# A change to a kernel

A Trainium2 kernel in Tile for eight cores. Each change is traced through the code before it is run; then its result is given, and at the end why.

## The inputs

From the reference program:

~~~python
kernel_name = 'mk_vit_tower_cls_d1_tok_img256_r4_722f26'
~~~

The reference program's inputs, by name, type and shape, before any split over the cores:

~~~text
x: bfloat16 [4, 64, 128, 64]
cls_tok: bfloat16 [1, 1, 64]
L0_tok_W: bfloat16 [64, 1152]
L0_attn_Wq: bfloat16 [64, 64]
L0_attn_bq: bfloat16 [64]
L0_attn_Wk: bfloat16 [64, 64]
L0_attn_bk: bfloat16 [64]
L0_attn_Wv: bfloat16 [64, 64]
L0_attn_bv: bfloat16 [64]
L0_attn_beta: bfloat16 [2]
L0_ffn_Wg: bfloat16 [64, 8]
L0_ffn_bg: bfloat16 [8]
L0_ffn_W1: bfloat16 [8, 64, 256]
L0_ffn_b1: bfloat16 [8, 256]
L0_ffn_W2: bfloat16 [8, 256, 64]
L0_ffn_b2: bfloat16 [8, 64]
~~~

## The kernel

This version passes the check below. Lines that stand in the diff are not repeated here, as marked.

~~~python
import math
import ml_dtypes
import numpy as np
import concourse.bass as bass
import concourse.tile as tile
from concourse import mybir
BF = mybir.dt.bfloat16
F32 = mybir.dt.float32
ALU = mybir.AluOpType
ACT = mybir.ActivationFunctionType
# ... lines 11 to 43 stand in the diff
    pos = np.asarray(pos, np.float64)
    r = [np.full(pos.shape, first)]
# ... lines 46 to 167 stand in the diff
        dve.memset(ones1[:], 1.0)
# ... lines 169 to 357 stand in the diff
            mv = sb.tile([128, 3, 2], F32, name=f"mv{hf}")
            for i, k in enumerate(tiles):
                dve.scalar_tensor_tensor(h2[:, k, :], o[:, i, 0:64], rinv[:, i:i + 1], hres[:, k, :],
                                         ALU.mult, ALU.add)
# ... lines 362 to 369 stand in the diff
                dve.tensor_scalar(xn2[:, i, :], h2[:, k, :], mv[:, i, 0:1], rs[:, i:i + 1], ALU.subtract, ALU.mult)
                if i < 2:
# ... lines 372 to 384 stand in the diff
                m = 1 if i == 2 else 128
                pe.matmul(lg[0:m, i * 8:i * 8 + 8], lhsT=lh, rhs=wg[:], start=True, stop=True)
            lgv = lg[:, 0:n * 8].rearrange("p (n e) -> p n e", e=8)
            m8 = sb.tile([128, 3, 8], F32, name=f"m8{hf}")
            for i in range(n):
                dve.max(m8[:, i, :], lg[:, i * 8:i * 8 + 8])
            sm = sb.tile([128, 3], F32, name=f"sm{hf}")
            dve.tensor_tensor(sm[:, 0:n], m8[:, 0:n, 0], m8[:, 0:n, 1], ALU.add)
            dd = sb.tile([128, 3, 8], F32, name=f"dd{hf}")
            dve.scalar_tensor_tensor(dd[:, 0:n], sm[:, 0:n].unsqueeze(2).to_broadcast([128, n, 8]), -0.5, lgv,
                                     ALU.mult, ALU.add)
            mk = sb.tile([128, 3, 8], F32, name=f"mk{hf}")
# ... lines 397 to 416 stand in the diff
                for i in range(4):
                    e, c = ep * 2 + i // 2, i % 2
                    pe.matmul(hp[:, i * 256:i * 256 + 256], lhsT=w1[:, e, c::2], rhs=xn2t[:, cols],
# ... lines 420 to 456 stand in the diff
            cc.remote_dma_broadcast_einops(every[:].rearrange("p r k d -> p r (k d)"),
# ... lines 458 to 467 stand in the diff
~~~

## The check

Each version is built for the chip and then run in the instruction-level simulator with its race detector on. The run must end, and the outputs must be finite and agree with the reference within bounds. A version can fail by a data race, a semaphore race, a deadlock, NaN or inf, wrong values, a read of memory that it has not written, or a refusal by the build. The simulator fills memory that was never written with NaN and refuses most reads of bytes that still belong to an earlier tile. Tile gives a tile its slot at its first write; tiles of one tag take their slots in the order in which the code first writes them, while other ready work may be reordered; a deadlock over slots is found when the kernel is built.

## Change 1, to the kernel above

~~~diff
--- before.py
+++ after.py
@@ -11,33 +11,33 @@
 AX = mybir.AxisListType
 EPS = 1e-5
 SCALES = (24.0, 720.0)
-C_ID, C_NEG, C_HALF, C_CEN, C_AVG, C_DFT, C_I2, C_BSEL, C_END = (
-    0, 128, 256, 384, 512, 640, 768, 832, 960)
+C_ID, C_AVG, C_CEN, C_I2, C_BSEL, C_END = 0, 128, 256, 320, 384, 512
 def input_shard_spec():
     return {"x": (("core_a", "core_b"), None, None, None)}
 def _bf(a):
     return np.ascontiguousarray(a.astype(ml_dtypes.bfloat16))
+def _dft():
+    c = np.zeros((36, 32))
+    t = np.arange(16)
+    rows = [np.cos(2 * np.pi * f * t / 16) / 4 for f in range(9)]
+    rows += [-np.sin(2 * np.pi * f * t / 16) / 4 * (0 < f < 8) for f in range(9)]
+    for q in range(2):
+        for f in range(18):
+            for jh in range(2):
+                for h in range(2):
+                    for j in range(4):
+                        c[q * 18 + f, q * 16 + jh * 8 + j * 2 + h] = rows[f][8 * h + 4 * jh + j]
+    return _bf(c)
 def _consts():
     c = np.zeros((128, C_END))
     c[:, C_ID:C_ID + 128] = np.eye(128)
-    c[:, C_NEG:C_NEG + 128] = -np.eye(128)
-    c[:, C_HALF:C_HALF + 128] = 0.5 * np.eye(128)
-    blk = np.kron(np.eye(2), np.ones((64, 64)) / 64.0)
-    c[:, C_CEN:C_CEN + 128] = np.eye(128) - blk
-    c[:, C_AVG:C_AVG + 128] = blk
-    t = np.arange(16)
-    rows = [np.cos(2 * np.pi * f * t / 16) / 4 for f in range(9)]
-    rows += [-np.sin(2 * np.pi * f * t / 16) / 4 for f in range(1, 8)]
-    for f in range(16):
-        for q in range(8):
-            for jh in range(2):
-                for h in range(2):
-                    for j in range(4):
-                        c[f * 8 + q, C_DFT + jh * 64 + q * 8 + h * 4 + j] = rows[f][8 * h + 4 * jh + j]
+    c[:, C_AVG:C_AVG + 128] = np.kron(np.eye(2), np.ones((64, 64)) / 64.0)
+    cen = np.eye(64) - np.ones((64, 64)) / 64.0
+    c[:, C_CEN:C_CEN + 64] = np.concatenate([cen, cen], 0)
     c[:, C_I2:C_I2 + 64] = np.concatenate([np.eye(64), np.eye(64)], 0)
-    for p in (1, 2, 65, 66):
+    for p in (65, 66):
         c[0, C_BSEL + p] = 1
-    for p in (3, 4, 67, 68):
+    for p in (67, 68):
         c[1, C_BSEL + p] = 1
     return _bf(c)
 def _trig(pos, first):
@@ -46,122 +46,113 @@
     for T in SCALES:
         r += [np.cos(2 * np.pi * pos / T), np.sin(2 * np.pi * pos / T)]
     return np.stack(r)
-def _key_tables():
-    col = np.arange(512)
-    k, nh, v = col // 128, (col // 64) % 2, col % 64
-    n = nh * 4 + k
-    a = _trig(1 + v * 16 + n, 1.0)
-    b = _trig(1 + v * 16 + n + 8, 1.0)
-    cls = _trig([0], 1.0)
-    return _bf(np.concatenate([a, cls, b], 1))
-def _query_tables():
+def _tables():
     col = np.arange(512)
     k, nh, v = col // 128, (col // 64) % 2, col % 64
     out = []
-    for pid in range(8):
-        n = (pid % 2) * 8 + nh * 4 + k
-        q = np.concatenate([_trig(1 + v * 16 + n, 0.0), _trig([0], 0.0)], 1)
-        out.append(q)
+    for half in range(2):
+        own = 1 + v * 16 + half * 8 + nh * 4 + k
+        oth = 1 + v * 16 + (1 - half) * 8 + nh * 4 + k
+        out.append(np.concatenate([_trig(np.concatenate([own, [0], oth]), 1.0),
+                                   _trig(np.concatenate([own, [0]]), 0.0)], 1))
     return _bf(np.stack(out))
-def _sel_tables():
-    s = np.zeros((8, 128, 1), np.float32)
-    for pid in range(8):
-        s[pid, (pid % 2) * 64:(pid % 2) * 64 + 64] = 1.0
+def _sel():
+    s = np.zeros((2, 128, 2), np.float32)
+    s[0, :, 0] = 1.0
+    s[1, :, 1] = 1.0
     return s
 def kernel(tc: tile.TileContext, ins: dict, outs: list) -> None:
     nc = tc.nc
     out = outs[0]
     x = ins["x"]
     pe, dve, act, pool, sp = nc.tensor, nc.vector, nc.scalar, nc.gpsimd, nc.sync
+    fdr = nc.inline_tensor(_dft(), name="dftc")
     cdr = nc.inline_tensor(_consts(), name="cst")
-    kdr = nc.inline_tensor(_key_tables(), name="ktab")
-    qdr = nc.inline_tensor(_query_tables(), name="qtab")
-    sdr = nc.inline_tensor(_sel_tables(), name="stab")
+    tdr = nc.inline_tensor(_tables(), name="trig")
+    sdr = nc.inline_tensor(_sel(), name="stab")
     with (
         tc.sbuf_pool(name="sb", bufs=1) as sb,
         tc.sbuf_pool(name="wk", bufs=2) as wk,
-        tc.psum_pool(name="pb", bufs=3) as pb,
-        tc.psum_pool(name="ps", bufs=2) as ps,
+        tc.psum_pool(name="pb", bufs=2) as pb,
+        tc.psum_pool(name="ps", bufs=3) as ps,
+        tc.psum_pool(name="pa", bufs=1) as pa,
     ):
         def big():
             return pb.tile([128, 1024], F32, tag="big", name="big")
         def small():
             return ps.tile([128, 512], F32, tag="small", name="small")
-        pid = pool.partition_id()
-        wf = sb.tile([128, 8, 64], BF, name="wf")
-        tw = ins["L0_tok_W"]
-        wv4 = tw[:, :].rearrange("(q i) (r f c) -> r f q i c", i=8, r=2, c=64)
+        def acc():
+            return pa.tile([128, 512], F32, tag="acc", name="acc")
+        row = lambda d: d.rearrange("(o p) -> o p", o=1)
+        col = lambda d: d.rearrange("(p o) -> p o", o=1)
+        warm = sb.tile([128, 512], BF, name="warm")
+        dve.memset(warm[:], 0.0)
+        wf = sb.tile([36, 32, 64], BF, name="wf")
+        dft = sb.tile([36, 32], BF, name="dft")
         cst = sb.tile([128, C_END], BF, name="cst")
-        xt = sb.tile([128, 17, 4, 64], BF, name="xt")
-        xsrc = x[0].rearrange("c (m jh j) v -> jh c m (j v)", jh=2, j=4)
+        for q in range(2):
+            (sp if q else act).dma_start(out=wf[q * 18:q * 18 + 18],
+                                         in_=ins["L0_tok_W"][q * 32:q * 32 + 32, :].rearrange("i (f c) -> f i c", c=64))
+        act.dma_start(out=dft[:], in_=fdr[:, :])
+        half_s = sp.partition_id() % 2
+        xt = sb.tile([128, 18, 4, 64], BF, name="xt")
+        xh = x[0].rearrange("c (hf m jh j) v -> hf jh c m (j v)", hf=2, jh=2, j=4)
+        own_src = xh[bass.ds(half_s, 1)].rearrange("a jh c m f -> (a jh) c m f")
+        oth_src = xh[bass.ds(1 - half_s, 1)].rearrange("a jh c m f -> (a jh) c m f")
+        xd = xt[:].rearrange("(jh c) m j v -> jh c m (j v)", jh=2)
+        for src, o in ((own_src, 0), (oth_src, 9)):
+            for m in (0, 4):
+                for jh in range(2):
+                    sp.dma_start(out=xd[jh, :, o + m:o + m + 4], in_=src[jh, :, m:m + 4])
+        act.dma_start(out=cst[:], in_=cdr[:, :])
+        half_p = pool.partition_id() % 2
+        blk8 = sb.tile([128, 4, 64], BF, name="blk8")
         padt = sb.tile([128, 64], BF, name="padt")
-        for f in range(9):
-            (sp if f % 2 else act).dma_start(out=wf[f * 8:f * 8 + 8, :, :], in_=wv4[0, f])
-        for f in range(7):
-            (sp if f % 2 else act).dma_start(out=wf[72 + f * 8:72 + f * 8 + 8, :, :], in_=wv4[1, f + 1])
-        sp.dma_start(out=cst[:], in_=cdr[:, :])
-        def xload(eng, jh, m0, m1):
-            eng.dma_start(
-                out=xt[jh * 64:jh * 64 + 64, m0:m1].rearrange("p m j v -> p m (j v)"),
-                in_=xsrc[jh, :, m0:m1])
-        xload(act, 0, 0, 9)
-        xload(sp, 1, 0, 9)
-        xload(act, 0, 9, 16)
-        xload(sp, 1, 9, 16)
+        xb = x[0].rearrange("c (m jh j) v -> m jh c (j v)", jh=2, j=4)
+        for jh in range(2):
+            pool.dma_start(out=blk8[jh * 64:jh * 64 + 64].rearrange("c j v -> c (j v)"), in_=xb[8, jh])
         pool.dma_start(out=padt[0:64, :], in_=x[0, :, 127, :])
         pool.dma_start(out=padt[64:128, :], in_=x[0, :, 127, :])
-        kta = sb.tile([69, 513], BF, name="kta")
-        ktb = sb.tile([128, 512], BF, name="ktb")
-        qta = sb.tile([69, 513], BF, name="qta")
-        qtb = sb.tile([128, 513], BF, name="qtb")
-        tqa = sb.tile([69, 513], BF, name="tqa")
-        tqb = sb.tile([5, 513], BF, name="tqb")
-        sel = sb.tile([128, 1], F32, name="sel")
-        pool.memset(ktb[0:64, :], 0.0)
-        pool.memset(qtb[0:64, :], 0.0)
-        pool.dma_start(out=kta[64:69, :], in_=kdr[:, 0:513])
-        pool.dma_start(out=ktb[0:5, :], in_=kdr[:, 513:1025])
-        pool.dma_start(out=tqa[64:69, :], in_=qdr[bass.ds(pid, 1), :, :].rearrange("a r c -> (a r) c"))
-        pool.dma_start(out=tqb[:], in_=qdr[bass.ds(pid, 1), :, :].rearrange("a r c -> (a r) c"))
-        pool.dma_start(out=sel[:], in_=sdr[bass.ds(pid, 1), :, :].rearrange("a r c -> (a r) c"))
+        sel = sb.tile([128, 2], F32, name="sel")
+        pool.dma_start(out=sel[:], in_=sdr[bass.ds(half_p, 1), :, :].rearrange("a r c -> (a r) c"))
         wq = sb.tile([64, 64], BF, name="wq")
-        wk_ = sb.tile([64, 2, 64], BF, name="wk_")
+        wkt = sb.tile([64, 64], BF, name="wkt")
         wvv = sb.tile([64, 64], BF, name="wvv")
         bq = sb.tile([64, 1], BF, name="bq")
         beta = sb.tile([2, 1], BF, name="beta")
-        hcls = sb.tile([64, 1], BF, name="hcls")
-        sp.dma_start(out=wq[:], in_=ins["L0_attn_Wq"][:, :])
-        sp.dma_start(out=wk_[:, 0, :], in_=ins["L0_attn_Wk"][:, :])
-        sp.dma_start(out=wk_[:, 1, :], in_=ins["L0_attn_Wk"][:, :])
-        sp.dma_start(out=wvv[:], in_=ins["L0_attn_Wv"][:, :])
-        col = lambda d: d.rearrange("(p o) -> p o", o=1)
-        row = lambda d: d.rearrange("(o p) -> o p", o=1)
-        sp.dma_start(out=bq[:], in_=col(ins["L0_attn_bq"][:]))
-        sp.dma_start(out=beta[:], in_=col(ins["L0_attn_beta"][:]))
-        sp.dma_start(out=hcls[:], in_=col(ins["cls_tok"][0, 0]))
+        uto = sb.tile([128, 512], BF, name="uto")
+        ut = sb.tile([128, 513], BF, name="ut")
+        kt = sb.tile([69, 1025], BF, name="kt")
+        qt = sb.tile([69, 513], BF, name="qt")
+        tq = sb.tile([69, 513], BF, name="tq")
         wva = sb.tile([69, 65], BF, name="wva")
-        wvb = sb.tile([128, 65], BF, name="wvb")
-        pool.memset(wva[:], 0.0)
-        pool.memset(wvb[:], 0.0)
-        pool.memset(wva[64:65, 64:65], 1.0)
-        pool.memset(wvb[0:1, 64:65], 1.0)
-        pool.dma_start(out=wva[64:65, 0:64], in_=row(ins["L0_attn_bv"][:]))
-        pool.dma_start(out=wvb[0:1, 0:64], in_=row(ins["L0_attn_bv"][:]))
         hres = sb.tile([128, 5, 64], F32, name="hres")
         clsb = sb.tile([1, 64], BF, name="clsb")
-        sp.dma_start(out=clsb[:], in_=ins["cls_tok"][0])
+        dve.memset(ut[64:128, 512:513], 0.0)
+        dve.memset(wva[:], 0.0)
+        dve.memset(wva[64:65, 64:65], 1.0)
+        act.dma_start(out=wq[:], in_=ins["L0_attn_Wq"][:, :])
+        act.dma_start(out=wkt[:], in_=ins["L0_attn_Wk"][:, :])
+        act.dma_start(out=wvv[:], in_=ins["L0_attn_Wv"][:, :])
+        pool.dma_start(out=ut[0:64, 512:513], in_=col(ins["cls_tok"][0, 0]))
+        pool.dma_start(out=bq[:], in_=col(ins["L0_attn_bq"][:]))
+        pool.dma_start(out=beta[:], in_=col(ins["L0_attn_beta"][:]))
+        pool.dma_start(out=kt[64:69, :], in_=tdr[bass.ds(half_p, 1), :, 0:1025].rearrange("a r c -> (a r) c"))
+        pool.dma_start(out=tq[64:69, :], in_=tdr[bass.ds(half_p, 1), :, 1025:1538].rearrange("a r c -> (a r) c"))
+        pool.dma_start(out=wva[64:65, 0:64], in_=row(ins["L0_attn_bv"][:]))
+        pool.dma_start(out=clsb[:], in_=ins["cls_tok"][0])
         w1 = sb.tile([65, 8, 256], BF, name="w1")
         w2 = sb.tile([128, 8, 2, 64], BF, name="w2")
         wg = sb.tile([65, 8], BF, name="wg")
         b2 = sb.tile([1, 512], BF, name="b2")
+        pool.dma_start(out=wg[0:64], in_=ins["L0_ffn_Wg"][:, :])
+        pool.dma_start(out=wg[64:65], in_=row(ins["L0_ffn_bg"][:]))
+        pool.dma_start(out=b2[:], in_=ins["L0_ffn_b2"][:, :].rearrange("(o e) d -> o (e d)", o=1))
         sp.dma_start(out=w1[0:64], in_=ins["L0_ffn_W1"][:, :, :].rearrange("e d h -> d e h"))
         sp.dma_start(out=w1[64:65].rearrange("p e h -> p (e h)"),
                      in_=ins["L0_ffn_b1"][:, :].rearrange("(o e) h -> o (e h)", o=1))
         sp.dma_start(out=w2[:].rearrange("p e c d -> p e (c d)"),
                      in_=ins["L0_ffn_W2"][:, :, :].rearrange("e (p c) d -> p e (c d)", c=2))
-        sp.dma_start(out=wg[0:64], in_=ins["L0_ffn_Wg"][:, :])
-        sp.dma_start(out=wg[64:65], in_=row(ins["L0_ffn_bg"][:]))
-        sp.dma_start(out=b2[:], in_=ins["L0_ffn_b2"][:, :].rearrange("(o e) d -> o (e d)", o=1))
         eps = sb.tile([128, 1], F32, name="eps")
         dve.memset(eps[:], EPS)
         ones1 = sb.tile([1, 128], BF, name="ones1")
@@ -169,189 +160,169 @@
         mhalf = sb.tile([128, 4], F32, name="mhalf")
         dve.memset(mhalf[:], -0.5)
         act.preload_act_table_set("natural_log_exp_and_others")
+        wps_ = big()
+        for i in range(12):
+            pe.matmul(wps_[:, 512:1024], lhsT=warm[:, 0:128], rhs=warm[:], start=True, stop=True)
         wps = small()
-        for i in range(8):
+        for i in range(16):
+            pe.matmul(wps[:, i * 32:i * 32 + 32], lhsT=wf[:, 2 * i:2 * i + 2, :].rearrange("p a c -> p (a c)"),
+                      rhs=dft[:], start=True, stop=True)
+        weff = sb.tile([128, 4, 128], BF, name="weff")
+        wsrc = wps[:].rearrange("p (i q jh t) -> p jh t q i", i=16, q=2, jh=2)
+        wdst = weff[:].rearrange("p j (h q i i2) -> p i2 (j h) q i", h=2, q=2, i2=2)
+        for i2 in range(2):
             for jh in range(2):
-                pe.matmul(wps[jh * 64:jh * 64 + 64, i * 64:i * 64 + 64], lhsT=wf[:, i, :],
-                          rhs=cst[:, C_DFT + jh * 64:C_DFT + jh * 64 + 64], start=True, stop=True)
-        weff = sb.tile([128, 8, 64], BF, name="weff")
-        wsrc = wps[:].rearrange("p (i q t) -> p t q i", i=8, q=8)
-        wdst = weff[:].rearrange("p t (q i) -> p t q i", i=8)
-        dve.tensor_copy(wdst[:, 0:4], wsrc[:, 0:4])
-        act.copy(wdst[:, 4:8], wsrc[:, 4:8])
-        sel8 = sb.tile([128, 1], F32, name="sel8")
-        dve.tensor_scalar(sel8[:], sel[:], 0.125, None, ALU.mult)
-        wq2 = sb.tile([64, 2, 64], BF, name="wq2")
-        pool.tensor_copy(wq2[:, 0], wq[:])
-        pool.tensor_copy(wq2[:, 1], wq[:])
+                d, s_ = wdst[jh * 64:jh * 64 + 64, i2], wsrc[i2 * 64:i2 * 64 + 64, jh]
+                if i2:
+                    act.copy(d, s_)
+                else:
+                    dve.tensor_copy(d, s_)
+        tmp = sb.tile([128, 2, 5, 64], F32, name="tmp")
+        for i in range(2):
+            pool.tensor_scalar(tmp[:, i, 0:4], blk8[:], sel[:, i:i + 1], None, ALU.mult)
+            pool.tensor_scalar(tmp[:, i, 4], padt[:], sel[:, 1 - i:2 - i], None, ALU.mult)
+            pool.tensor_tensor(xt[:, 8 + 9 * i], tmp[:, i, 0:4], tmp[:, i, 4:5].to_broadcast([128, 4, 64]), ALU.add)
+        def tokens(o, dst):
+            u = big()
+            for m in (0, 4):
+                for j in range(4):
+                    pe.matmul(u[:, m * 64:m * 64 + 256], lhsT=weff[:, j, :], rhs=xt[:, o + m:o + m + 4, j, :],
+                              start=(j == 0), stop=(j == 3))
+            for j in range(4):
+                pe.matmul(u[:, 512:576], lhsT=weff[:, j, :], rhs=xt[:, o + 8, j, :], start=(j == 0), stop=(j == 3))
+            dv = dst[:, 0:512].rearrange("p (k nh v) -> p nh k v", k=4, nh=2)
+            act.copy(dv[0:64], u[0:64, 0:512].rearrange("p (nh k v) -> p nh k v", nh=2, k=4))
+            dve.tensor_copy(dv[64:128], u[64:128, 64:576].rearrange("p (nh k v) -> p nh k v", nh=2, k=4))
+        def ln1(src, n, dst, nm):
+            hv = big()
+            for g in range(2):
+                pe.matmul(hv[g * 64:g * 64 + 64, 0:n], lhsT=cst[:, C_CEN:C_CEN + 64], rhs=src[:, g * 256:g * 256 + n],
+                          start=True, stop=True)
+            sq = sb.tile([128, n], BF, name=f"sq{nm}")
+            act.activation(sq[:], hv[:, 0:n], ACT.Square)
+            pe.matmul(hv[:, 512:512 + n], lhsT=cst[:, C_AVG:C_AVG + 128], rhs=sq[:], start=True, stop=True)
+            rstd = sb.tile([128, n], F32, name=f"rstd{nm}")
+            act.activation(rstd[:], hv[:, 512:512 + n], ACT.Ln, bias=eps[:])
+            act.activation(rstd[:], rstd[:], ACT.Exp, scale=-0.5)
+            dve.tensor_tensor(dst[0:64, 0:256], hv[0:64, 0:256], rstd[0:64, 0:256], ALU.mult)
+            dve.tensor_tensor(dst[0:64, 256:256 + n], hv[64:128, 0:n], rstd[64:128, :], ALU.mult)
+        tokens(0, ut)
+        ln1(ut, 257, kt[:, 0:513], "a")
         aps = small()
-        wkf = wk_[:].rearrange("p a d -> p (a d)")
-        pe.matmul(aps[:, 0:128], lhsT=wq2[:].rearrange("p a d -> p (a d)"), rhs=wkf, start=True, stop=True)
-        pe.matmul(aps[:, 128:129], lhsT=wkf, rhs=bq[:], start=True, stop=True)
-        pe.matmul(aps[:, 129:130], lhsT=cst[0:2, C_BSEL:C_BSEL + 128], rhs=beta[:], start=True, stop=True)
-        sa = sb.tile([69, 128], BF, name="sa")
-        sbm = sb.tile([128, 128], BF, name="sbm")
-        scl = sb.tile([64, 128], BF, name="scl")
-        pool.memset(sa[64:69, :], 0.0)
-        pool.memset(sbm[0:64, :], 0.0)
-        dve.tensor_scalar(sa[0:64, :], aps[0:64, 0:128], sel8[0:64, :], None, ALU.mult)
-        dve.tensor_scalar(sbm[64:128, :], aps[64:128, 0:128], sel8[64:128, :], None, ALU.mult)
-        dve.tensor_scalar(scl[:], aps[0:64, 0:128], 0.125, None, ALU.mult)
-        uq = sb.tile([128, 1], F32, name="uq")
-        dve.tensor_scalar(uq[:], aps[:, 128:129], 0.125, None, ALU.mult)
-        bcol = sb.tile([128, 1], F32, name="bcol")
-        dve.tensor_copy(bcol[:], aps[:, 129:130])
-        seli = sb.tile([128, 64], BF, name="seli")
-        dve.tensor_scalar(seli[:], cst[:, C_I2:C_I2 + 64], sel[:], None, ALU.mult)
-        wvv2 = sb.tile([64, 128], BF, name="wvv2")
-        pool.tensor_copy(wvv2[:, 0:64], wvv[:])
-        pool.tensor_copy(wvv2[:, 64:128], wvv[:])
-        wvp = ps.tile([128, 64], BF, tag="small", name="wvp")
-        pe.transpose(wvp[:], wvv2[:], cst[0:64, C_ID:C_ID + 64])
-        dve.tensor_copy(wva[0:64, 0:64], wvp[0:64, :])
-        dve.tensor_copy(wvb[64:128, 0:64], wvp[64:128, :])
-        dve.tensor_scalar(qta[64:69, :], tqa[64:69, :], bcol[64:69, :], None, ALU.mult)
-        dve.tensor_scalar(qtb[0:5, :], tqb[:], bcol[0:5, :], None, ALU.mult)
-        def ln_cols(p0, h_sb, hc_ps, var_ps, sq, lnv, rstd, dst):
-            p1 = p0 + 64
-            pe.matmul(hc_ps, lhsT=cst[p0:p1, C_CEN + p0:C_CEN + p1], rhs=h_sb, start=True, stop=True)
-            act.activation(sq, hc_ps, ACT.Square)
-            pe.matmul(var_ps, lhsT=cst[p0:p1, C_AVG + p0:C_AVG + p1], rhs=sq, start=True, stop=True)
-            act.activation(lnv, var_ps, ACT.Ln, bias=eps[p0:p1])
-            act.activation(rstd, lnv, ACT.Exp, scale=-0.5)
-            dve.tensor_tensor(dst, hc_ps, rstd, ALU.mult)
-        cps = small()
-        csq = sb.tile([64, 1], BF, name="csq")
-        cl = sb.tile([64, 2], F32, name="cl")
-        ln_cols(0, hcls[:], cps[0:64, 0:1], cps[0:64, 1:2], csq[:], cl[:, 0:1], cl[:, 1:2], kta[0:64, 512:513])
-        pe.matmul(cps[:, 2:3], lhsT=scl[:], rhs=kta[0:64, 512:513], start=True, stop=True)
-        dve.tensor_scalar(qta[0:64, 512:513], cps[0:64, 2:3], uq[0:64, :], None, ALU.add)
-        dve.tensor_scalar(qtb[64:128, 512:513], cps[64:128, 2:3], uq[64:128, :], None, ALU.add)
-        ktcb = sb.tile([69, 128], BF, name="ktcb")
-        dve.tensor_copy(ktcb[:], kta[:, 512:513].to_broadcast([69, 128]))
-        pe.matmul(cps[:, 3:68], lhsT=ktcb[:], rhs=wva[:], start=True, stop=True)
-        vcb = sb.tile([128, 65], BF, name="vcb")
-        dve.tensor_copy(vcb[:], cps[:, 3:68])
-        pool.tensor_copy(xt[:, 16], padt[:].unsqueeze(1).to_broadcast([128, 4, 64]))
-        ht = sb.tile([128, 512], BF, name="ht")
-        sq = sb.tile([128, 512], BF, name="sq")
-        lnv = sb.tile([128, 512], F32, name="lnv")
-        rstd = sb.tile([128, 512], F32, name="rstd")
-        for g in range(2):
-            p0, p1 = g * 64, g * 64 + 64
-            tok = big()
-            for s in range(8):
-                h, j = s // 4, s % 4
-                pe.matmul(tok[p0:p1, 0:512], lhsT=weff[:, h * 4 + j, :],
-                          rhs=xt[:, g * 8 + h:g * 8 + h + 8, j, :].rearrange("p (nh k) v -> p k nh v", nh=2),
-                          start=(s == 0), stop=(s == 7))
-            dve.tensor_copy(ht[p0:p1, 0:256], tok[p0:p1, 0:256])
-            act.copy(ht[p0:p1, 256:512], tok[p0:p1, 256:512])
-            hv = big()
-            ln_cols(p0, ht[p0:p1, :], hv[p0:p1, 0:512], hv[p0:p1, 512:1024], sq[p0:p1, :],
-                    lnv[p0:p1, :], rstd[p0:p1, :], kta[0:64, 0:512] if g == 0 else ktb[64:128, :])
-        gps = big()
-        pe.matmul(gps[:, 0:512], lhsT=sa[:], rhs=kta[:, 0:512], start=True, stop=False)
-        pe.matmul(gps[:, 0:512], lhsT=sbm[:], rhs=ktb[:], start=False, stop=True)
-        act.activation(qta[0:64, 0:512], gps[0:64, 0:512], ACT.Identity, bias=uq[0:64, :])
-        dve.tensor_scalar(qtb[64:128, 0:512], gps[64:128, 0:512], uq[64:128, :], None, ALU.add)
-        vps = big()
-        vsb = sb.tile([128, 8, 65], BF, name="vsb")
-        for j in range(8):
-            if j < 4:
-                lh, rh = kta[:, j * 128:j * 128 + 128], wva[:]
-            else:
-                lh, rh = ktb[:, (j - 4) * 128:(j - 3) * 128], wvb[:]
-            o = (j // 4) * 512 + (j % 4) * 65
-            pe.matmul(vps[:, o:o + 65], lhsT=lh, rhs=rh, start=True, stop=True)
-        dve.tensor_copy(vsb[:, 0:4].rearrange("p j d -> p (j d)"), vps[:, 0:260])
-        act.copy(vsb[:, 4:8].rearrange("p j d -> p (j d)"), vps[:, 512:772])
-        hrp = small()
-        for k in range(4):
-            pe.matmul(hrp[:, k * 64:k * 64 + 64], lhsT=ht[:, k * 128:k * 128 + 128], rhs=seli[:], start=True, stop=True)
-        pool.memset(hres[:, 4, :], 0.0)
-        act.copy(hres[:, 0:4].rearrange("p k d -> p (k d)"), hrp[:, 0:256])
-        pool.tensor_copy(hres[0:1, 4, :], clsb[:])
+        pe.matmul(aps[0:64, 0:64], lhsT=wq[:], rhs=wkt[:], start=True, stop=True)
+        pe.matmul(aps[0:64, 64:65], lhsT=wkt[:], rhs=bq[:], start=True, stop=True)
+        pe.matmul(aps[:, 65:66], lhsT=cst[0:2, C_BSEL:C_BSEL + 128], rhs=beta[:], start=True, stop=True)
+        sa = sb.tile([64, 64], BF, name="sa")
+        dve.tensor_scalar(sa[:], aps[0:64, 0:64], 0.125, None, ALU.mult)
+        uq = sb.tile([128, 2], F32, name="uq")
+        dve.tensor_scalar(uq[0:64, 0:1], aps[0:64, 64:65], 0.125, None, ALU.mult)
+        dve.tensor_copy(uq[64:69, 1:2], aps[64:69, 65:66])
+        dve.tensor_scalar(qt[64:69, :], tq[64:69, :], uq[64:69, 1:2], None, ALU.mult)
+        wvp = ps.tile([64, 64], BF, tag="small", name="wvp")
+        pe.transpose(wvp[:], wvv[:], cst[0:64, C_ID:C_ID + 64])
+        dve.tensor_copy(wva[0:64, 0:64], wvp[:])
+        half = sb.tile([128, 128], BF, name="half")
+        pool.tensor_scalar(half[:], cst[:, C_ID:C_ID + 128], 0.5, None, ALU.mult)
+        neg = sb.tile([128, 128], BF, name="neg")
+        pool.tensor_scalar(neg[:], cst[:, C_ID:C_ID + 128], -1.0, None, ALU.mult)
+        g0, g1 = small(), small()
+        pe.matmul(g0[0:64, 0:256], lhsT=sa[:], rhs=kt[0:64, 0:256], start=True, stop=True)
+        pe.matmul(g1[0:64, 0:257], lhsT=sa[:], rhs=kt[0:64, 256:513], start=True, stop=True)
+        act.activation(qt[0:64, 0:256], g0[0:64, 0:256], ACT.Identity, bias=uq[0:64, 0:1])
+        dve.tensor_scalar(qt[0:64, 256:513], g1[0:64, 0:257], uq[0:64, 0:1], None, ALU.add)
+        tokens(9, uto)
+        ln1(uto, 256, kt[:, 513:1025], "b")
         mxr = sb.tile([128, 4], F32, name="mxr")
-        scp = small()
+        mxb = sb.tile([128, 4], BF, name="mxb")
+        lastp = small()
         for k in range(4):
             s = big()
             qs = slice(k * 128, k * 128 + 128)
-            pe.matmul(s[:, 0:512], lhsT=qta[:, qs], rhs=kta[:, 0:512], start=True, stop=True)
-            pe.matmul(s[:, 512:1024], lhsT=qtb[:, qs], rhs=ktb[:], start=True, stop=True)
-            pe.matmul(scp[:, k:k + 1], lhsT=qta[:, qs], rhs=kta[:, 512:513], start=True, stop=True)
+            pe.matmul(s[:, 0:512], lhsT=qt[:, qs], rhs=kt[:, 0:512], start=True, stop=True)
+            pe.matmul(s[:, 512:1024], lhsT=qt[:, qs], rhs=kt[:, 512:1024], start=True, stop=True)
+            pe.matmul(lastp[:, k:k + 1], lhsT=qt[:, qs], rhs=kt[:, 1024:1025], start=True, stop=True)
             dve.reduce_max(mxr[:, k:k + 1], s[:], AX.X)
-        mxb = sb.tile([128, 4], BF, name="mxb")
-        dve.tensor_tensor(mxb[:], mxr[:], scp[:, 0:4], ALU.max)
-        pcd = sb.tile([128, 4], F32, name="pcd")
-        pc = sb.tile([128, 4], F32, name="pc")
-        dve.scalar_tensor_tensor(pcd[:], mxb[:], -1.0, scp[:, 0:4], ALU.mult, ALU.add)
-        act.activation(pc[:], pcd[:], ACT.Exp)
+        dve.tensor_tensor(mxb[:], mxr[:], lastp[:, 0:4], ALU.max)
+        s = big()
+        pe.matmul(s[0:1, 0:512], lhsT=qt[:, 512:513], rhs=kt[:, 0:512], start=True, stop=True)
+        pe.matmul(s[0:1, 512:1024], lhsT=qt[:, 512:513], rhs=kt[:, 512:1024], start=True, stop=True)
+        pe.matmul(lastp[0:1, 4:5], lhsT=qt[:, 512:513], rhs=kt[:, 1024:1025], start=True, stop=True)
+        cmx = sb.tile([1, 1], F32, name="cmx")
+        dve.reduce_max(cmx[:], s[0:1, :], AX.X)
+        dve.tensor_tensor(cmx[:], cmx[:], lastp[0:1, 4:5], ALU.max)
         mrp = small()
         for k in range(4):
-            qs = slice(k * 128, k * 128 + 128)
-            pe.matmul(mrp[0:1, qs], lhsT=mxb[:, k:k + 1], rhs=cst[:, C_NEG:C_NEG + 128], start=True, stop=True)
-            pe.matmul(mrp[64:65, qs], lhsT=mxb[:, k:k + 1], rhs=cst[:, C_NEG:C_NEG + 128], start=True, stop=True)
-        dve.tensor_copy(qtb[0:1, 0:512], mrp[0:1, :])
-        act.copy(qta[64:65, 0:512], mrp[64:65, :])
-        cq = small()
-        for j in range(8):
-            if j < 4:
-                lh, rh = kta[:, j * 128:j * 128 + 128], qta[:, 512:513]
-            else:
-                lh, rh = ktb[:, (j - 4) * 128:(j - 3) * 128], qtb[:, 512:513]
-            pe.matmul(cq[:, j:j + 1], lhsT=lh, rhs=rh, start=True, stop=True)
-        cm = sb.tile([128, 1], BF, name="cm")
-        dve.reduce_max(cm[:], cq[:, 0:8], AX.X)
-        pe.matmul(cq[0:1, 16:144], lhsT=cm[:], rhs=cst[:, C_ID:C_ID + 128], start=True, stop=True)
-        pe.matmul(cq[0:1, 144:145], lhsT=kta[:, 512:513], rhs=qta[:, 512:513], start=True, stop=True)
-        cnm = sb.tile([1, 1], BF, name="cnm")
-        dve.tensor_reduce(cnm[:], cq[0:1, 16:145], AX.X, ALU.max, negate=True)
-        pe.matmul(cq[:, 160:161], lhsT=ones1[:], rhs=cnm[:], start=True, stop=True)
-        cnb = sb.tile([128, 1], F32, name="cnb")
-        dve.tensor_copy(cnb[:], cq[:, 160:161])
-        pq = sb.tile([128, 9], BF, name="pq")
-        act.activation(pq[:, 0:8], cq[:, 0:8], ACT.Exp, bias=cnb[:])
-        act.activation(pq[0:1, 8:9], cq[0:1, 144:145], ACT.Exp, bias=cnb[0:1])
+            pe.matmul(mrp[64:65, k * 128:k * 128 + 128], lhsT=mxb[:, k:k + 1], rhs=neg[:], start=True, stop=True)
+        dve.tensor_copy(qt[64:65, 0:512], mrp[64:65, :])
+        dve.tensor_scalar(qt[64:65, 512:513], cmx[:], -1.0, None, ALU.mult)
+        vsb = sb.tile([128, 8, 65], BF, name="vsb")
+        kcol = [j * 128 if j < 4 else j * 128 + 1 for j in range(8)]
+        def values(g):
+            vps = small()
+            for j in range(4):
+                c0 = kcol[g * 4 + j]
+                pe.matmul(vps[:, j * 65:j * 65 + 65], lhsT=kt[:, c0:c0 + 128], rhs=wva[:], start=True, stop=True)
+            dve.tensor_copy(vsb[:, g * 4:g * 4 + 4].rearrange("p j d -> p (j d)"), vps[:, 0:260])
+        ops = acc()
+        def scores(hf, g):
+            s = big()
+            for j in range(4):
+                c0 = kcol[g * 4 + j]
+                pe.matmul(s[:, j * 256:j * 256 + 256], lhsT=kt[:, c0:c0 + 128], rhs=qt[:, hf * 256:hf * 256 + 256],
+                          start=True, stop=True)
+            p = wk.tile([128, 4, 256], BF, name=f"p{hf}{g}", bufs=1)
+            act.activation(p[:].rearrange("p a b -> p (a b)"), s[:], ACT.Exp)
+            return p
+        def pv(hf, g, p):
+            for kk in range(2):
+                k = hf * 2 + kk
+                for j in range(4):
+                    pe.matmul(ops[:, k * 65:k * 65 + 65], lhsT=p[:, j, kk * 128:kk * 128 + 128],
+                              rhs=vsb[:, g * 4 + j, :], start=(g == 0 and j == 0 and k == 0), stop=(g == 1 and j == 3),
+                              skip_group_check=True)
+        pt = {}
+        pt[0, 0] = scores(0, 0)
+        values(0)
+        pt[1, 0] = scores(1, 0)
+        pv(0, 0, pt[0, 0])
+        pv(1, 0, pt[1, 0])
+        ktcb = sb.tile([69, 128], BF, name="ktcb")
+        pool.tensor_copy(ktcb[:], kt[:, 512:513].to_broadcast([69, 128]))
+        cps = small()
+        pe.matmul(cps[:, 0:65], lhsT=ktcb[:], rhs=wva[:], start=True, stop=True)
+        for k in range(4):
+            pe.matmul(cps[:, 65 + k:66 + k], lhsT=qt[:, k * 128:k * 128 + 128], rhs=kt[:, 512:513], start=True, stop=True)
+        vcb = sb.tile([128, 65], BF, name="vcb")
+        dve.tensor_copy(vcb[:], cps[:, 0:65])
+        pc = sb.tile([128, 4], F32, name="pc")
+        act.activation(pc[:], cps[:, 65:69], ACT.Exp)
+        hrp = small()
+        for k in range(4):
+            pe.matmul(hrp[:, k * 64:k * 64 + 64], lhsT=ut[:, k * 128:k * 128 + 128], rhs=cst[:, C_I2:C_I2 + 64],
+                      start=True, stop=True)
+        pool.memset(hres[:, 4, :], 0.0)
+        dve.tensor_copy(hres[:, 0:4].rearrange("p k d -> p (k d)"), hrp[:, 0:256])
+        pool.tensor_copy(hres[0:1, 4, :], clsb[:])
+        pt[0, 1] = scores(0, 1)
+        values(1)
+        pv(0, 1, pt[0, 1])
         xn2t = sb.tile([65, 513], BF, name="xn2t")
         pool.memset(xn2t[64:65, :], 1.0)
         h2 = sb.tile([128, 5, 64], F32, name="h2")
         ot = [sb.tile([128, 3, 65], F32, name=f"ot{i}") for i in range(2)]
-        pool.memset(ot[0][:, 2, :], 1.0)
+        pool.memset(ot[1][:, 2, :], 1.0)
         wts = sb.tile([128, 5, 8], F32, name="wts")
-        for hf in range(2):
+        def ln2(hf):
             cols = slice(hf * 256, hf * 256 + 256)
-            ops = small()
-            for g in range(2):
-                s = big()
-                for j in range(4):
-                    if g == 0:
-                        lh, rh = kta[:, j * 128:j * 128 + 128], qta[:, cols]
-                    else:
-                        lh, rh = ktb[:, j * 128:j * 128 + 128], qtb[:, cols]
-                    pe.matmul(s[:, j * 256:j * 256 + 256], lhsT=lh, rhs=rh, start=True, stop=True)
-                p = wk.tile([128, 4, 256], BF, name="p")
-                act.activation(p[:].rearrange("p a b -> p (a b)"), s[:], ACT.Exp)
-                for kk in range(2):
-                    for j in range(4):
-                        pe.matmul(ops[:, kk * 65:kk * 65 + 65], lhsT=p[:, j, kk * 128:kk * 128 + 128],
-                                  rhs=vsb[:, g * 4 + j, :], start=(g == 0 and j == 0 and kk == 0), stop=(g == 1 and j == 3),
-                                  skip_group_check=True)
             o = ot[hf]
-            n = 2
-            tiles = [2 * hf, 2 * hf + 1]
+            tiles = [2 * hf, 2 * hf + 1] + ([4] if hf else [])
+            n = len(tiles)
             for kk in range(2):
                 k = tiles[kk]
-                dve.scalar_tensor_tensor(o[:, kk, :], vcb[:], pc[:, k:k + 1], ops[:, kk * 65:kk * 65 + 65],
+                dve.scalar_tensor_tensor(o[:, kk, :], vcb[:], pc[:, k:k + 1], ops[:, k * 65:k * 65 + 65],
                                          ALU.mult, ALU.add)
-            if hf == 0:
-                oc = small()
-                for j in range(8):
-                    pe.matmul(oc[0:1, 0:65], lhsT=pq[:, j:j + 1], rhs=vsb[:, j, :], start=(j == 0), stop=False)
-                pe.matmul(oc[0:1, 0:65], lhsT=pq[0:1, 8:9], rhs=vcb[0:1, :], start=False, stop=True)
-                dve.tensor_copy(o[0:1, 2, :], oc[0:1, 0:65])
-                n = 3
-                tiles = [0, 1, 4]
+            if hf:
+                dve.tensor_copy(o[0:1, 2, :], cq[0:1, 64:129])
             rinv = sb.tile([128, 3], F32, name=f"rinv{hf}")
             dve.reciprocal(rinv[:, 0:n], o[:, 0:n, 64])
             st = sb.tile([128, 3, 6], F32, name=f"st{hf}")
@@ -362,8 +333,12 @@
                 dve.bn_stats(st[:, i, :], h2[:, k, :])
                 dve.bn_aggr(mv[:, i, :], st[:, i, :])
             rs = sb.tile([128, 3], F32, name=f"rs{hf}")
-            dve.tensor_scalar(rs[:, 0:n], mv[:, 0:n, 1], EPS, None, ALU.add)
-            pool.tensor_tensor(rs[:, 0:n], rs[:, 0:n], mhalf[:, 0:n], ALU.pow)
+            if hf == 0:
+                act.activation(rs[:, 0:n], mv[:, 0:n, 1], ACT.Ln, bias=eps[:])
+                act.activation(rs[:, 0:n], rs[:, 0:n], ACT.Exp, scale=-0.5)
+            else:
+                dve.tensor_scalar(rs[:, 0:n], mv[:, 0:n, 1], EPS, None, ALU.add)
+                pool.tensor_tensor(rs[:, 0:n], rs[:, 0:n], mhalf[:, 0:n], ALU.pow)
             xn2 = sb.tile([128, 3, 64], BF, name=f"xn2{hf}")
             tp = ps.tile([64, 512], BF, tag="small", name="tp")
             for i, k in enumerate(tiles):
@@ -372,13 +347,12 @@
                     pe.transpose(tp[:, i * 128:i * 128 + 128], xn2[:, i, :], cst[:, C_ID:C_ID + 128])
                 else:
                     pe.transpose(tp[:, 256:257], xn2[0:1, i, :], cst[0:1, C_ID:C_ID + 1])
-            dve.tensor_copy(xn2t[0:64, cols], tp[:, 0:256])
-            if hf == 0:
-                dve.tensor_copy(xn2t[0:64, 512:513], tp[:, 256:257])
-        for hf in range(2):
-            n = 3 if hf == 0 else 2
+            w = 257 if hf else 256
+            dve.tensor_copy(xn2t[0:64, hf * 256:hf * 256 + w], tp[:, 0:w])
+        def gate(hf):
+            n = 3 if hf else 2
             lg = small()
-            if hf == 0:
+            if hf:
                 dve.memset(lg[:, 16:24], 0.0)
             for i in range(n):
                 lh = xn2t[:, 512:513] if i == 2 else xn2t[:, (2 * hf + i) * 128:(2 * hf + i + 1) * 128]
@@ -397,20 +371,27 @@
             dve.tensor_tensor(mk[:, 0:n], lgv, m8[:, 0:n, 1:2].to_broadcast([128, n, 8]), ALU.is_ge)
             th = sb.tile([128, 3, 8], F32, name=f"th{hf}")
             act.activation(th[:, 0:n], dd[:, 0:n], ACT.Tanh)
-            dve.scalar_tensor_tensor(wts[:, 2 * hf:2 * hf + 2], th[:, 0:2], 1.0, mk[:, 0:2], ALU.add, ALU.mult)
-            if hf == 0:
-                dve.scalar_tensor_tensor(wts[:, 4:5], th[:, 2:3], 1.0, mk[:, 2:3], ALU.add, ALU.mult)
+            dve.scalar_tensor_tensor(wts[:, 2 * hf:2 * hf + n], th[:, 0:n], 1.0, mk[:, 0:n], ALU.add, ALU.mult)
+        ln2(0)
+        pt[1, 1] = scores(1, 1)
+        cq = small()
+        for j in range(8):
+            pe.matmul(cq[:, j:j + 1], lhsT=kt[:, kcol[j]:kcol[j] + 128], rhs=qt[:, 512:513], start=True, stop=True)
+        pe.matmul(cq[0:1, 8:9], lhsT=kt[:, 512:513], rhs=qt[:, 512:513], start=True, stop=True)
+        pq = sb.tile([128, 9], BF, name="pq")
+        act.activation(pq[:, 0:8], cq[:, 0:8], ACT.Exp)
+        act.activation(pq[0:1, 8:9], cq[0:1, 8:9], ACT.Exp)
+        for j in range(8):
+            pe.matmul(cq[0:1, 64:129], lhsT=pq[:, j:j + 1], rhs=vsb[:, j, :], start=(j == 0), stop=False)
+        pe.matmul(cq[0:1, 64:129], lhsT=pq[0:1, 8:9], rhs=vcb[0:1, :], start=False, stop=True)
+        pv(1, 1, pt[1, 1])
+        gate(0)
         mine = sb.tile([128, 5, 64], BF, name="mine")
         pool.memset(mine[:, 4, :], 0.0)
-        for hf in range(2):
+        def experts(hf):
             cols = slice(hf * 256, hf * 256 + 256)
-            y = big()
-            for kk in range(2):
-                pe.matmul(y[:, kk * 512:kk * 512 + 512], lhsT=ones1[:], rhs=b2[:], start=True, stop=False,
-                          skip_group_check=True)
             z = sb.tile([128, 2, 8, 64], BF, name=f"z{hf}")
-            yv = y[:].rearrange("p (k e d) -> p k e d", k=2, e=8)
-            f = small()
+            f = acc()
             fv = f[:, 0:128].rearrange("p (k d) -> p k d", k=2)
             for ep in range(4):
                 hp = big()
@@ -420,37 +401,46 @@
                               start=True, stop=True)
                 hb = wk.tile([128, 4, 256], BF, name="hb")
                 act.activation(hb[:].rearrange("p a b -> p (a b)"), hp[:], ACT.Gelu)
+                y = small()
+                yv = y[:, 0:256].rearrange("p (k e d) -> p k e d", k=2, e=2)
+                for kk in range(2):
+                    pe.matmul(y[:, kk * 128:kk * 128 + 128], lhsT=ones1[:], rhs=b2[:, ep * 128:ep * 128 + 128],
+                              start=(kk == 0), stop=False, skip_group_check=True)
                 for i in range(4):
                     e, c = ep * 2 + i // 2, i % 2
                     for kk in range(2):
-                        pe.matmul(yv[:, kk, e, :], lhsT=hb[:, i, kk * 128:kk * 128 + 128], rhs=w2[:, e, c, :],
+                        pe.matmul(yv[:, kk, i // 2, :], lhsT=hb[:, i, kk * 128:kk * 128 + 128], rhs=w2[:, e, c, :],
                                   start=False, stop=(c == 1), skip_group_check=True)
                 es = slice(ep * 2, ep * 2 + 2)
-                dve.tensor_tensor(z[:, :, es, :], yv[:, :, es, :],
+                dve.tensor_tensor(z[:, :, es, :], yv,
                                   wts[:, 2 * hf:2 * hf + 2, es].unsqueeze(3).to_broadcast([128, 2, 2, 64]), ALU.mult)
                 for e in range(ep * 2, ep * 2 + 2):
-                    pe.matmul(fv, lhsT=cst[:, C_HALF:C_HALF + 128], rhs=z[:, :, e, :], start=(e == 0), stop=(e == 7))
+                    pe.matmul(fv, lhsT=half[:], rhs=z[:, :, e, :], start=(e == 0), stop=(e == 7))
             dve.tensor_tensor(mine[:, 2 * hf:2 * hf + 2, :], fv, h2[:, 2 * hf:2 * hf + 2, :], ALU.add)
-            if hf == 0:
-                hp = small()
-                for i in range(16):
-                    pe.matmul(hp[:, i:i + 1], lhsT=w1[:, i // 2, i % 2::2], rhs=xn2t[:, 512:513], start=True, stop=True)
-                hcb = sb.tile([128, 16], BF, name="hcb")
-                act.activation(hcb[:], hp[:, 0:16], ACT.Gelu)
-                yc = small()
-                pe.matmul(yc[0:1, :], lhsT=ones1[:, 0:1], rhs=b2[:], start=True, stop=False, skip_group_check=True)
-                for i in range(16):
-                    e, c = i // 2, i % 2
-                    pe.matmul(yc[0:1, e * 64:e * 64 + 64], lhsT=hcb[:, i:i + 1], rhs=w2[:, e, c, :], start=False,
-                              stop=(c == 1), skip_group_check=True)
-                zc = sb.tile([1, 8, 64], BF, name="zc")
-                dve.tensor_tensor(zc[:], yc[0:1, :].rearrange("p (e d) -> p e d", e=8),
-                                  wts[0:1, 4, :].unsqueeze(2).to_broadcast([1, 8, 64]), ALU.mult)
-                fc = small()
-                for e in range(8):
-                    pe.matmul(fc[0:1, 0:64], lhsT=cst[0:1, C_HALF:C_HALF + 1], rhs=zc[:, e, :], start=(e == 0),
-                              stop=(e == 7))
-                dve.tensor_tensor(mine[0:1, 4, :], fc[0:1, 0:64], h2[0:1, 4, :], ALU.add)
+        def experts_cls():
+            hp = small()
+            for i in range(16):
+                pe.matmul(hp[:, i:i + 1], lhsT=w1[:, i // 2, i % 2::2], rhs=xn2t[:, 512:513], start=True, stop=True)
+            hcb = sb.tile([128, 16], BF, name="hcb")
+            act.activation(hcb[:], hp[:, 0:16], ACT.Gelu)
+            yc = small()
+            pe.matmul(yc[0:1, :], lhsT=ones1[:, 0:1], rhs=b2[:], start=True, stop=False, skip_group_check=True)
+            for i in range(16):
+                e, c = i // 2, i % 2
+                pe.matmul(yc[0:1, e * 64:e * 64 + 64], lhsT=hcb[:, i:i + 1], rhs=w2[:, e, c, :], start=False,
+                          stop=(c == 1), skip_group_check=True)
+            zc = sb.tile([1, 8, 64], BF, name="zc")
+            dve.tensor_tensor(zc[:], yc[0:1, :].rearrange("p (e d) -> p e d", e=8),
+                              wts[0:1, 4, :].unsqueeze(2).to_broadcast([1, 8, 64]), ALU.mult)
+            fc = small()
+            for e in range(8):
+                pe.matmul(fc[0:1, 0:64], lhsT=half[0:1, 0:1], rhs=zc[:, e, :], start=(e == 0), stop=(e == 7))
+            dve.tensor_tensor(mine[0:1, 4, :], fc[0:1, 0:64], h2[0:1, 4, :], ALU.add)
+        experts(0)
+        ln2(1)
+        gate(1)
+        experts_cls()
+        experts(1)
         every = sb.tile([128, 8, 5, 64], BF, name="every")
         with tc.collective(replica_groups=[list(range(8))], shared_outs=[every[:]], sems=1) as cc:
             (recv,) = cc.sems
@@ -458,10 +448,9 @@
                                            mine[:].rearrange("p k d -> p (k d)"),
                                            remote_sem=recv, repeat="R p f -> S p R f")
             cc.wait_inc(recv, 16, acquire=[every[:]])
-        for b in range(4):
-            dst = out[b, 1:1025, :].rearrange("(v hf nh k) d -> nh hf v (k d)", hf=2, nh=2, k=4)
-            for nh in range(2):
-                for hf in range(2):
-                    (sp if hf else act).dma_start(
-                        out=dst[nh, hf], in_=every[nh * 64:nh * 64 + 64, 2 * b + hf, 0:4, :].rearrange("p k d -> p (k d)"))
-            sp.dma_start(out=out[b, 0:1, :], in_=every[0:1, 2 * b, 4, :])
+        ov = out[:, 1:1025, :].rearrange("b (v hf nh k) d -> hf nh v b (k d)", hf=2, nh=2, k=4)
+        ev = every[:, :, 0:4, :].rearrange("p (b hf) k d -> p hf b (k d)", hf=2)
+        for nh in range(2):
+            for hf in range(2):
+                (sp if nh else act).dma_start(out=ov[hf, nh], in_=ev[nh * 64:nh * 64 + 64, hf])
+        sp.dma_start(out=out[:, 0, :].rearrange("(o b) d -> o b d", o=1), in_=every[0:1, 0:8:2, 4, :])
~~~

### Trace

1. Hunks in order.
   - Constants: `C_*` re-laid to 512 columns, new `_dft` [36,32].
   - Tables: `_tables` [2,5,1538], `_sel` [2,128,2].
   - Pools: `pb` 2 x two banks, `ps` 3, new `pa` 1.
   - Loads: `wf` [36,32,64], `xt` with 18 blocks, `blk8`, `padt`, one `kt` [69,1025], `qt`, `tq`.
   - Weights and tokens: `weff` [128,4,128], `tokens`, `ln1`.
   - Attention: maxima, `values`, `scores`, `pv`, `ops` in tag `acc`.
   - `ln2`, `gate`, `experts`, `experts_cls`: CLS moves to `hf == 1`; `y` is per pair; `f` uses `acc`.
   - Output: five DMAs in place of twenty.

2. Banks: 2 x 2 + 3 + 1 = 8, exactly the eight banks that the Trainium skill's PSUM page gives. `u[:, 512:576]` starts the second bank, and no matmul output crosses a bank: 256+256 columns, then 64.

3. Does the new DFT layout agree with `weff`? `wf` partition q*18+f holds row 32q+i. For i=0 the matmul gives partitions (a,c) and columns q*16+jh*8+j*2+h; i=15 fills columns 480:512. `wsrc` splits (i q jh t) with t = j*2+h. `wdst` places h*64+q*32+i*2+i2, which is h*64+d for d = 32q+2i+i2. Copies go from partitions i2*64 to jh*64, starts 0 or 64, over 64 partitions. Sine rows 0 and 8 are zeroed, which matches the omitted old rows. The mapping agrees.

4. Halo blocks: for half 0, `sel` is (1,0). Slot 8 = `blk8`*1 + `padt`*0, and slot 17 = `blk8`*0 + `padt`*1. For half 1 the two exchange. `xb[8, jh]` is block 8, the first of the second half, and row 127 is the pad. DMAs fill slots 0..7 and 9..16, so all 18 slots have a writer before `tokens`.

5. Tokens: `u` rows 0:64 hold the h=0 part of block m, rows 64:128 the h=1 part. `u[64:128, 64:576]` shifts by one block, so column n pairs block n with n+1, as the old pair of matmuls did. Stacked `C_CEN` sums and centres both halves with K=128. CLS column 512 has `cls_tok` below and `dve.memset(ut[64:128, 512:513], 0.0)` above. `ln1` with n=257 reads columns 0:257 and 256:513 and writes 0:256 and 256:513; n=256 writes 513:1025 of `kt`. Complete. The vector reads of `hv[64:128, 0:n]` and `rstd[64:128, :]` start at 64 in both inputs, hence in one quadrant.

6. Is each `kt`/`qt` row written first? Rows 64:69 of `kt` come by DMA and 0:64 from `ln1`. `qt[64:69]` is `tq` times `uq[64:69, 1:2]`; `C_BSEL` gives row 64 a zero, 65,66 the first beta, 67,68 the second. `qt[0:64]` is filled at 0:256 and 256:513. The maxima read 0:512, 512:1024 and 1024:1025, so all 1025 keys, with row 64 at zero. Afterwards row 64 becomes minus the maximum. `scores`, `cps` and `cq` then carry the same shift, so numerator and denominator agree. `mxb` is bf16 before negation, so the copy into `qt` is exact. Key starts `kcol` run 0,128,256,384,513,...,897; the last slice ends at 1025.

7. Accumulation in `ops`: the only start is (g=0,j=0,k=0). The PSUM page says it clears the bank's bits for the written quadrants, so first writes at k=1,2,3 overwrite and g=1 adds. Tile's bank tracking keeps PE writes and the vector reads of k=0,1 apart. `pv(1,1)` does not start again. In `y`, kk=0 alone starts; kk=1 overwrites cleared bits and expert matmuls add. `f` starts at e=0 in a bank of its own. No second start lands inside an open group.

8. Does tag `acc` with one slot deadlock? `experts(0)` first writes `f`, while `ops` is still read for k=2,3 in `ln2(1)`, which the code issues afterwards:
   `ops[:, k * 65:k * 65 + 65]`.
   So `f` waits for those two vector reads. Their inputs are `vcb`, `pc` and `ops` after `pv(1, 1, pt[1, 1])`, all before `experts(0)`. Their output `ot[1]` has its own slot. Neither needs `f`, `hb`, `y` or `mine`, and they are not first writes in tag `acc`, so ready work may move ahead of the stalled `f`. There is no cycle in the dependences, only a forced hoist. A builder unable to hoist would stop here; this is the place of greatest doubt.

9. Tag `small`, three slots: order is wps, aps, wvp, g0, g1, lastp, mrp, vps, cps, hrp, vps, tp, cq, lg, four y, tp, lg, hp, yc, fc, four y. `cq` is held until `ln2(1)` copies `cq[0:1, 64:129]`. During `experts(0)` the remaining two slots turn over through `lg` and `y`, whose reader needs only `wts` from `gate(0)`. Copying `cq` needs no slot. `g1` takes the slot of `wps`, `aps` or `wvp`, all with readers independent of `g1`. Tag `big` never holds a tile past its own `exp` or `Gelu`. Closed.

10. CLS moves: `tiles` for hf=1 is [2,3,4], so `wts[:, 2:5]` receives tiles 2,3,4. `tp[:, 0:257]` goes to `xn2t` 256:513. `cq` is read only when hf=1, after its closure name is bound. `ot[1][:, 2, :]` is memset to 1, keeping rows 1..127 finite: h2 is 1, variance 0, EPS added. `lg[:, 16:24]` is zeroed for hf=1 where only row 0 is matmul output.

11. Engines: the Pool operations read `cst`, `blk8`, `padt`, `kt`, `clsb`, all SBUF, so the rule against GpSimd in PSUM is kept. SP and Pool each take their own `partition_id()`. `(a jh)` merges a dimension of size 1, so no stride is lost in meaning. Output DMAs pair [64,4,256] with [64,4,256], and CLS [1,4,64] with ranks 0,2,4,6.

12. Weighing: indices, writers and accumulation groups close. The riskiest new access is `f` in the slot of `ops`, closed by the `ln2(1)` reads depending on nothing later than `pv(1, 1, pt[1, 1])`. Residual risks are a slot deadlock there and a refusal over the size-1 merge or `1 - half_s`. The forecast is a pass.

Verdict before the run: it passes the check (chance of passing: 74 in 100).

### Result

The version passed the check.

## Why change 1 passed

A near version read memory that it had not written, or went out of bounds:

~~~text
concourse.bass_interp.WorkerFailure: Worker process crashed during simulation: 1 (exit code 1), 2 (exit code 1), 3 (exit code 1), 4 (exit code 1), 7 (exit code 1), 8 (exit code 1)
Worker 1 raised ValueError: wf_111: access pattern [[4096, 9], [64, 64], [1, 64]] at element offset 0, with 2-byte elements, spans bytes [0, 8192) of each partition, counted from the tensor's first byte there, but the tensor's bytes there are [0, 1024). On trn2 a run past the end does not wrap into the next partition: it lands on whatever is allocated after the tensor in the same one. Keep the access inside the tensor, or allocate one tensor that covers the whole range
[cut]
~~~

From that version to this one:

~~~diff
--- before.py
+++ after.py
@@ -18,14 +18,14 @@
     return np.ascontiguousarray(a.astype(ml_dtypes.bfloat16))
 def _dft():
-    c = np.zeros((128, 128))
+    c = np.zeros((36, 32))
     t = np.arange(16)
     rows = [np.cos(2 * np.pi * f * t / 16) / 4 for f in range(9)]
-    rows += [-np.sin(2 * np.pi * f * t / 16) / 4 for f in range(1, 8)]
-    for f in range(16):
-        for q in range(8):
+    rows += [-np.sin(2 * np.pi * f * t / 16) / 4 * (0 < f < 8) for f in range(9)]
+    for q in range(2):
+        for f in range(18):
             for jh in range(2):
                 for h in range(2):
                     for j in range(4):
-                        c[f * 8 + q, jh * 64 + q * 8 + j * 2 + h] = rows[f][8 * h + 4 * jh + j]
+                        c[q * 18 + f, q * 16 + jh * 8 + j * 2 + h] = rows[f][8 * h + 4 * jh + j]
     return _bf(c)
 def _consts():
@@ -88,10 +88,10 @@
         warm = sb.tile([128, 512], BF, name="warm")
         dve.memset(warm[:], 0.0)
-        wf = sb.tile([128, 8, 64], BF, name="wf")
-        wv4 = ins["L0_tok_W"][:, :].rearrange("(q i) (r f c) -> r f q i c", i=8, r=2, c=64)
-        dft = sb.tile([128, 128], BF, name="dft")
+        wf = sb.tile([36, 32, 64], BF, name="wf")
+        dft = sb.tile([36, 32], BF, name="dft")
         cst = sb.tile([128, C_END], BF, name="cst")
-        act.dma_start(out=wf[0:72].rearrange("(f q) i c -> f q i c", q=8), in_=wv4[0])
-        act.dma_start(out=wf[72:128].rearrange("(f q) i c -> f q i c", q=8), in_=wv4[1, 1:8])
+        for q in range(2):
+            (sp if q else act).dma_start(out=wf[q * 18:q * 18 + 18],
+                                         in_=ins["L0_tok_W"][q * 32:q * 32 + 32, :].rearrange("i (f c) -> f i c", c=64))
         act.dma_start(out=dft[:], in_=fdr[:, :])
         half_s = sp.partition_id() % 2
@@ -165,13 +165,17 @@
             pe.matmul(wps_[:, 512:1024], lhsT=warm[:, 0:128], rhs=warm[:], start=True, stop=True)
         wps = small()
-        for i in range(8):
+        for i in range(16):
+            pe.matmul(wps[:, i * 32:i * 32 + 32], lhsT=wf[:, 2 * i:2 * i + 2, :].rearrange("p a c -> p (a c)"),
+                      rhs=dft[:], start=True, stop=True)
+        weff = sb.tile([128, 4, 128], BF, name="weff")
+        wsrc = wps[:].rearrange("p (i q jh t) -> p jh t q i", i=16, q=2, jh=2)
+        wdst = weff[:].rearrange("p j (h q i i2) -> p i2 (j h) q i", h=2, q=2, i2=2)
+        for i2 in range(2):
             for jh in range(2):
-                pe.matmul(wps[jh * 64:jh * 64 + 64, i * 64:i * 64 + 64], lhsT=wf[:, i, :],
-                          rhs=dft[:, jh * 64:jh * 64 + 64], start=True, stop=True)
-        weff = sb.tile([128, 4, 128], BF, name="weff")
-        wsrc = wps[:].rearrange("p (i q t) -> p t q i", i=8, q=8)
-        wdst = weff[:].rearrange("p j (h q i) -> p (j h) q i", h=2, i=8)
-        dve.tensor_copy(wdst[:, 0:4], wsrc[:, 0:4])
-        act.copy(wdst[:, 4:8], wsrc[:, 4:8])
+                d, s_ = wdst[jh * 64:jh * 64 + 64, i2], wsrc[i2 * 64:i2 * 64 + 64, jh]
+                if i2:
+                    act.copy(d, s_)
+                else:
+                    dve.tensor_copy(d, s_)
         tmp = sb.tile([128, 2, 5, 64], F32, name="tmp")
         for i in range(2):
~~~

The place where the near version broke is the load of `wf`. The near version wrote `wf[0:72].rearrange("(f q) i c -> f q i c", q=8)` on a [128, 8, 64] tile. That view puts f on dim 0 with a step of eight partitions and q on a later dim stepping whole partitions. The message shows how it was taken: nine rows, then `[64, 64]` and `[1, 64]`, 64 x 64 elements x 2 bytes = 8192 bytes per partition, while the tile has 8 x 64 x 2 = 1024. The Trainium skill's SBUF and DMA pages state the rule: the partition comes from dim 0 alone, and later dims run on inside that partition.

This version gives each partition a whole row: `wf = sb.tile([36, 32, 64], BF, name="wf")`, filled by `out=wf[q * 18:q * 18 + 18]`. Dim 0 is 18 consecutive partitions, and the later dims cover 32 x 64 x 2 = 4096 bytes, exactly the tile's row. The rows of `L0_tok_W` are split in halves over the two DMAs of the loop on `q`, the reordering is on the DRAM side alone, `rearrange("i (f c) -> f i c", c=64)`, and `_dft` and the `weff` copies follow the new order, so the values still agree.

On a chip. No chip run of this version is shown, and a pass in the simulator leaves that open.

The trace in hindsight. The forecast was right. Step 3 checked the layout that mattered, partition q*18+f with row 32q+i, though it did not test the partition rule on `wf` itself. Step 9 gives the order of tag `small` correctly, but its sentence on tag `big` is false: `wps_`, the `u` of `tokens`, the `hv` of `ln1` and the `s` of the maxima are `big` tiles too, and none of them ends in an `exp` or `Gelu` of its own. `u` is held until its two copies, `hv` until the multiplications by `rstd`, and that `s` until `reduce_max`. None of these readers needs a later `big` tile, so the conclusion stands. Step 11's list of what the Pool operations read leaves out `sel`, `tmp`, `rs` and `mhalf`, which are SBUF tiles as well. The run settles the doubt in steps 8 and 12 about `f` taking the slot of `ops`, and those about the size-1 merge and `1 - half_s`: the build accepted all three.

To carry over. When a change re-lays an SBUF tile that a DMA fills, check that only dim 0 of the SBUF-side pattern steps partitions and that the later dims fit in one partition's bytes of the tile.
